# A change to a kernel

A Trainium2 kernel in raw Bass. Each change is traced through the code before it is run; then its result is given, and at the end why.

## The inputs

From the reference program:

~~~python
kernel_name = 'mk_adaln_d1_jaxref_r4_eba5d7'
~~~

The reference program's inputs, by name, type and shape:

~~~text
L0_attn_x: float32 [2, 4096, 256]
L0_attn_ln1_w: float32 [2, 256]
L0_attn_ln2_w: float32 [2, 256]
L0_attn_x_maa: float32 [2, 256]
L0_attn_w_maa: float32 [2, 256]
L0_attn_k_maa: float32 [2, 256]
L0_attn_v_maa: float32 [2, 256]
L0_attn_r_maa: float32 [2, 256]
L0_attn_g_maa: float32 [2, 256]
L0_attn_tm_w1: float32 [2, 256, 160]
L0_attn_tm_w2: float32 [2, 5, 32, 256]
L0_attn_td_w1: float32 [2, 256, 64]
L0_attn_td_w2: float32 [2, 64, 256]
L0_attn_time_decay: float32 [2, 4, 64]
L0_attn_time_first: float32 [2, 4, 64]
L0_attn_Wr: float32 [2, 256, 256]
L0_attn_Wk: float32 [2, 256, 256]
L0_attn_Wv: float32 [2, 256, 256]
L0_attn_Wo: float32 [2, 256, 256]
L0_attn_Wg: float32 [2, 256, 256]
L0_attn_gn_w: float32 [2, 256]
L0_attn_gn_b: float32 [2, 256]
L0_attn_ck_maa: float32 [2, 256]
L0_attn_cr_maa: float32 [2, 256]
L0_attn_cWk: float32 [2, 256, 768]
L0_attn_cWv: float32 [2, 768, 256]
L0_attn_cWr: float32 [2, 256, 256]
L0_attn_ln_out_w: float32 [256]
L0_ffn_w_gate: float32 [704, 256]
L0_ffn_w_up: float32 [704, 256]
L0_ffn_w_down: float32 [256, 704]
L0_c: float32 [2, 256]
L0_wmod: float32 [256, 1536]
~~~

## The kernel

This version passes the check below. Parts that the changes do not touch are left out, as marked.

~~~python
import math
from contextlib import ExitStack
import concourse.bass as bass
from concourse import mybir
ALU = mybir.AluOpType
ACT = mybir.ActivationFunctionType
F32 = mybir.dt.float32
U8 = mybir.dt.uint8
AX = mybir.AxisListType
P = 128
EPS = 1e-5
BLOCK = 16
# ... lines 13 to 16 left out
PE, DVE, AC, POOL = "PE", "DVE", "ACT", "POOL"
# ... lines 18 to 212 left out
    if kind in ("lna", "lnb", "turn"):
        return f"{kind}.{arg.rstrip('01')}"
    if kind in ("mf", "lev", "sc", "rs", "cp", "cq", "ck", "st"):
        return f"{kind}.{arg[1]}"
    if kind in ("centre", "norm", "abs", "grid", "warm"):
# ... lines 218 to 223 left out
    named = {(b, stage_name(*stage)): stage for b, stages in enumerate(streams) for stage in stages}
    found = {}
    for engine, text in ORDER.items():
        found[engine] = []
        for group in text.split(";"):
            head, _, names = group.strip().partition(" ")
            for name in names.split():
                b, lag = (int(x) for x in head.split("/"))
                found[engine].append((b, *named[b, name], lag))
    return found
def listed(streams, text, N):
    named = {(b, stage_name(*stage)): stage for b, stages in enumerate(streams) for stage in stages}
    found = []
    for group in text.split(";"):
        head, _, names = group.strip().partition(" ")
        for name in names.split():
            i, b = (int(x) for x in head.split("/"))
            found.append((i % N, b, *named[b, name]))
    return found
MIX_PSUM = {("turn.tm", "x"): "B", ("mix", "m"): "C", ("mf.0", "m"): "A", ("mf.1", "m"): "B", ("mf.3", "m"): "C", ("pw1", "d"): "A",
            ("pk", "k"): "B", ("pr", "r"): "C", ("pw2", "w"): "AB", ("lev.1", "a"): "AB",
            ("pv", "v"): "C", ("lev.2", "a"): "AB", ("lev.3", "a"): "AB", ("pg", "g"): "C",
            ("kt", "k"): "C", ("so", "s"): "C", ("so", "o"): "AB", ("yt", "y"): "AB",
            ("wo", "o"): "A"}
SHARED_PSUM = [("mf.2", "m"), ("so", "t"), ("turn.cm", "x"), ("ck.0", "k"), ("ck.1", "k"), ("ck.2", "k"), ("cr", "r"), ("cv", "v"), ("xt", "x"), ("dn", "o")]
SHARED_PSUM += [(f"gu.{c}.{u}", use) for c in range(2) for u in range(2) for use in "gu"] + [(f"ht.{c}", use) for c in range(2) for use in "ab"]
SECOND = """0 mf.2 m; 2 ck.1 k; 2 cr r; 3 ck.0 k; 3 ck.1 k; 3 ck.2 k; 3 cv v; 4 dn o; 4 gu.0.0 g; 4 gu.0.1 g; 4 gu.1.0 g; 4 gu.1.1
    u; 4 ht.0 b; 4 ht.1 a"""
SECOND = {" ".join(x.split()) for x in SECOND.split(";")}
EVENTS = {
    "ln_stats": (["lna"], 2), "ln_mv": (["lna"], 2), "ln_var": (["lna"], 1), "ln_rstd": (["lna"], 1), "ln_xn": (["lnb"], 2),
    "h_done": (["h0", "hf"], 2), "x2_done": (["x2"], 2),
# ... lines 256 to 262 stand in the diff
    "q_neg": (["qa"], 1), "q_abs": (["qa"], 1), "q_sum": (["qc"], 1), "q_grid": (["qc"], 1), "q_out": (["qc"], 1),
    "ffn_sig": (["gu"], 1), "y_done": (["dn"], 1),
}
def adaln_rwkv_fp4_kernel(nc, a, out):
    B, T, D = a["L0_attn_x"].shape
    L, _, E5 = a["L0_attn_tm_w1"].shape
    E = E5 // 5
    ED = a["L0_attn_td_w1"].shape[2]
    _, H, HS = a["L0_attn_time_decay"].shape
    FF = a["L0_attn_cWk"].shape[2]
    I = a["L0_ffn_w_gate"].shape[0]
    KC = D // P
    HP = P // HS
    NC = B
    TT = NC * P
    N = T // P
    FT = FF // P
    IT = -(-I // P)
    LAST = I - (IT - 1) * P
    KH = 2
    IH = I // KH
    LEVELS = (P // 2).bit_length() - 1
    HH = P // 2
    NB = D // BLOCK
    IB = I // BLOCK
    W = NC * D
    SCHED = schedule(L, NC, LEVELS, KH)
    PLACES = orders(SCHED)
    CHAN, FFN = L, 2 * L
    BANKS = [[0, 1, 2], [3, 4, 5]]
    SHARED = [6, 7]
    RUN = {engine: listed(SCHED, HEAD[engine], N)
           + [(t - lag, b, kind, arg) for t in range(HEAD_BLOCKS, N - TAIL_BLOCKS) for b, kind, arg, lag in places if 0 <= t - lag < N]
           + listed(SCHED, TAIL[engine], N) for engine, places in PLACES.items()}
    MIXED_BEFORE, mixed = {}, {CHAN: 0, CHAN + 1: 0}
    for i, b, kind, arg in RUN[POOL]:
        if kind == "cv":
            mixed[b] += 1
        elif kind == "cmix":
            MIXED_BEFORE[i, b] = mixed[2 * CHAN + 1 - b]
    BASE, TOTAL = {}, {}
    for b, stages in enumerate(SCHED):
# ... lines 305 to 311 stand in the diff
                TOTAL[name, b] = n
    HOME, PLAN, BEFORE = {}, {}, {}
    uses, last = [0] * 8, [(k, 1) for k in range(8)]
    for b, kind, arg, _ in PLACES[PE]:
        for stage, use in SHARED_PSUM:
            if stage == stage_name(kind, arg):
                HOME[b, kind, arg, use] = (SHARED[f"{b} {stage} {use}" in SECOND],)
        for (stage, use), letters in MIX_PSUM.items():
            if b < CHAN and stage == stage_name(kind, arg):
                PLAN[b, kind, arg, use] = tuple(BANKS[b]["ABC".index(x)] for x in letters)
    HOME.update(PLAN)
    PLAN = {}
    def place(key, ks):
        PLAN[key] = (ks, uses[ks[0]])
        BEFORE[key] = sorted({last[k] for k in ks})
        uses[ks[0]] += 1
        for k in ks:
            last[k] = (ks[0], uses[ks[0]] + 1)
    for i, b, kind, arg in RUN[PE]:
        for home, ks in HOME.items():
            if home[:3] == (b, kind, arg):
                place((i, *home), ks)
        if kind == "warm":
            BEFORE[i, b, kind, arg, "idle"] = [last[WARM[arg][0]]]
        if kind == "wt":
            g, n = arg
            for k in SHARED if g < 2 else SHARED[n % 2:n % 2 + 1]:
                place((0, "weights", g, n, k), (k,))
    with ExitStack() as ctx:
        def sb(name, shape, dt=F32):
            return ctx.enter_context(nc.sbuf_tensor(name, shape, dt))
# ... lines 343 to 364 left out
        masks = sb("masks", [P, LEVELS, NC * KC * HH // 2], U8)
        dmask = sb("dmask", [P, NC * KC, HH], U8)
# ... lines 367 to 379 left out
        sxrk = each("sxrk", [P, 3 * W])
        mixin = each("mixin", [P, 3, KC, TT])
        lora = each("lora", [P, 2, TT])
        dec = each("dec", [P, 2, W])
        bonus = each("bonus", [P, NC * KC * 2, 3 * HH // 2])
        tok = each("tok", [P, 3, W])
        att = each("att", [P, HP, NC * KC, HH])
        S = each("S", [P, 2, KC, NC, HS])
# ... lines 388 to 399 left out
        sx = [sxrk[b][:, 0:W].rearrange("p (k t) -> p k t", k=KC) for b in range(L)] + [pair(chan[:, 1, :])] * L
        xn = [flat(mixin[b][:, 0]).rearrange("p (c d) -> p c d", d=D) for b in range(L)] + [chan[:, 0, :].rearrange("p (c d) -> p c d", d=D)] * L + [xn_ffn]
        rk = [sxrk[b][:, W:3 * W].rearrange("p (a k t) -> p a k t", a=2, k=KC) for b in range(L)]
        q_out, q_magic, q_s, q_norm, ffn_h = (ffn_work[:, n * I:(n + 1) * I] for n in range(5))
        xqT = ffn_work[:, 5 * I:5 * I + W].rearrange("p (k t) -> p k t", k=KC)
        hqT = ffn_work[:, 5 * I + W:5 * I + W + IT * TT].rearrange("p (j t) -> p j t", j=IT)
# ... lines 406 to 408 left out
        gg = [pair(bonus[b][:, :, :].rearrange("p g m -> p (g m)")[:, 0:W]) for b in range(L)]
# ... lines 410 to 416 left out
        Sdec = [lora[b][:, 0, :] for b in range(L)]
# ... lines 418 to 423 left out
        r_last, k_last = ([mixin[b][:, a] for b in range(L)] for a in range(2))
# ... lines 425 to 429 left out
        def heads(ap):
            return ap.rearrange("p (h e) -> p h e", e=HS)
        def rows_of(ap):
            return ap.rearrange("p (c t) -> p c t", c=NC)
        def decays(b, j):
            if j == 1:
                return wdec[b]
            return tots[b][:, W - (W >> (j - 2)):W - (W >> (j - 1))]
        def level_at(j):
            return {1: 0, 2: 3 * W // 4, 3: 0, 4: W // 4, 5: W // 2, 6: 3 * W // 4}[j]
        ps_all = ctx.enter_context(nc.psum_tensor("ps_all", [P, 8, 512], F32))
        ps = [ps_all[:, k, :] for k in range(8)]
        ev = {name: {b: sem(f"{name}{b}") for b in range(2 * L + 1) if (name, b) in TOTAL} for name in EVENTS}
# ... lines 443 to 448 left out
        consts, su_pe, su_act, su_dve, su_pool, mod_step, wv_step, passed, pe_passed = (
            sem(n) for n in ("consts", "su_pe", "su_act", "su_dve", "su_pool", "mod_step", "wv_step", "passed", "pe_passed"))
# ... lines 451 to 453 left out
        def bank(b, kind, arg, use, n=0):
            return ps[HOME[b, kind, arg, use][n]]
# ... lines 456 to 460 left out
        def after(eng, i, name, b, kind, arg, k=None):
            m = EVENTS[name][1] if k is None else k
            eng.wait_ge(ev[name][b], i * TOTAL[name, b] + BASE[name, b, kind, arg] + m)
        def filled(eng, i, b, kind, arg, use):
            ks, n = PLAN[i, b, kind, arg, use]
            eng.wait_ge(full[ks[0]], n + 1)
        def emptied(eng, i, b, kind, arg, use):
            ks, n = PLAN[i, b, kind, arg, use]
            eng.wait_ge(free[ks[0]], n + 2)
# ... lines 470 to 476 left out
        def free_of(b, kind, arg, use):
            return free[HOME[b, kind, arg, use][0]]
# ... lines 479 to 515 left out
        def quant_grid(v, n, ng, norm, magic, dst, wait, sig):
            nb = n // BLOCK
            wait(v, "q_abs", 1)
            v.scalar_tensor_tensor(norm[:, 0:n], magic[:, 0:n], 1.5 * 2.0 ** 22, norm[:, 0:n], ALU.max, ALU.add).then_inc(sig["q_sum"], 1)
# ... lines 520 to 532 left out
        q_sig = {n: ev[n][FFN] for n in Q_EVENTS}
# ... lines 534 to 540 left out
        def first(i):
# ... lines 542 to 544 left out
        def _(sp):
# ... lines 546 to 573 left out
            sp.sem_inc(stored, 16)
# ... lines 575 to 578 left out
            def load(t):
                emptied(sp, t - 1, 0, "wo", 0, "o")
# ... lines 581 to 600 left out
        def _(pool):
# ... lines 602 to 608 left out
            for j in range(LEVELS):
                half = 1 << j
                m = fmasks[:, j, :].rearrange("p (n h) -> p n h", h=half)
                pool.affine_select(out=m, in_=m, compare_op=ALU.is_ge, fill=0.0, base=0,
                                   pattern=[[-2 * half, P // 2 // half], [0, half]], channel_multiplier=1).then_inc(su_pool, 1)
            pool.wait_ge(su_pool, 4 + LEVELS)
            for j in range(LEVELS):
                half = 1 << j
                m = fmasks[:, j, :].rearrange("p (n h) -> p n h", h=half)
                pool.affine_select(out=m, in_=m, compare_op=ALU.is_ge, fill=0.0, base=half - 1,
                                   pattern=[[2 * half, P // 2 // half], [0, half]], channel_multiplier=-1).then_inc(su_pool, 1)
            pool.wait_ge(su_pool, 4 + 2 * LEVELS)
            pool.wait_ge(consts, 1)
            for q in range(2):
                p, t = slice(q * HH, (q + 1) * HH), slice(q * HH // 2, (q + 1) * HH // 2)
                for n in range(NC * KC):
                    pool.tensor_copy(masks[p, :, n * HH // 2:(n + 1) * HH // 2], fmasks[p, :, t]).then_inc(su_pool, 1)
                    pool.tensor_copy(dmask[p, n, :], ident[p, q * HH:(q + 1) * HH]).then_inc(su_pool, 1)
            pool.wait_ge(su_pool, 4 + 2 * LEVELS + 4 * NC * KC)
            for l in range(L):
                pool.memset(att[l][:, :, :, :], 0.0).then_inc(su_pool, 1)
                pool.memset(S[l][:, :, :, :, :], 0.0).then_inc(su_pool, 1)
# ... lines 631 to 639 left out
            def lna(i, b, s):
                after(pool, i, "ln_var", b, "lna", s)
                pool.tensor_tensor(rstd[b][:, :], var[b][:, :], powc[:, 0:NC], ALU.pow).then_inc(ev["ln_rstd"][b], 1)
            def shift(i, b, kind, l, stage):
                h = hT[kind, l]
                emptied(pool, i, b, "turn", f"{kind}{l}", "x")
                pool.tensor_tensor(sx[b][:, :, :].rearrange("p k (c t) -> p (k c) t", t=P), h[:, :, :, 0:P].rearrange("p k c t -> p (k c) t"),
                                   h[:, :, :, 1:P + 1].rearrange("p k c t -> p (k c) t"), ALU.subtract).then_inc(ev["shifted"][b], 1)
            def mix(i, b, l):
                shift(i, b, "tm", l, "mix")
            def cmix(i, b, l):
                if MIXED_BEFORE[i, b]:
                    pool.wait_ge(ev["cm_done"][2 * CHAN + 1 - b], MIXED_BEFORE[i, b])
                shift(i, b, "cm", l, "cmix")
            def mf(i, b, lf):
                l, f = lf
                emptied(pool, i, b, *(("pw2", l, "w") if f == 4 else ("mf", lf, "m")))
                m = mixes(b, f).rearrange("p k (c t) -> p (k c) t", t=P)
                pool.tensor_tensor(m, m, hT["tm", l][:, :, :, 1:P + 1].rearrange("p k c t -> p (k c) t"), ALU.add).then_inc(ev["mixed"][b], 1)
            def tot(i, b, l):
                after(pool, i, "decay", b, "pw2", l)
                for j in range(1, LEVELS + 1):
# ... lines 662 to 664 left out
                    pool.tensor_tensor(decays(b, j + 1), t[:, :, 0], t[:, :, 1], ALU.mult).then_inc(ev["tots"][b], 1)
            def st(i, b, lh):
                l, half = lh
                if not half and not (i == 0):
                    emptied(pool, i - 1, b, "so", l, "t")
                if half:
                    emptied(pool, i, b, "so", l, "s")
                else:
                    after(pool, i, "tots", b, "tot", l)
                t = decays(b, LEVELS + 1).rearrange("p (g two) -> p g two", two=2)[:, :, half]
                pool.tensor_tensor(Sdec[b].rearrange("p (g e) -> p g e", e=HS), S[b][:, half].rearrange("p k c e -> p (k c) e"),
                                   t.unsqueeze(2).broadcast_to([P, KC * NC, HS]), ALU.mult).then_inc(ev["state_decayed"][b], 1)
            def gnb(i, b, l):
                after(pool, i, "gn_var", b, "gna", l)
                pool.tensor_tensor(grstd[b][:, :], gvar[b][:, :], powc[:, :], ALU.pow).then_inc(ev["gn_rstd"][b], 1)
            def yt(i, b, l):
                emptied(pool, i, b, "pg", l, "g")
                emptied(pool, i, b, "yt", l, "y")
                pool.tensor_tensor(o_T[b], o_T[b], gg[b][:, :, :], ALU.mult).then_inc(ev["gated"][b], 1)
            def cv(i, b, l):
                if l == 0 and i > 1:
                    emptied(pool, i - 2, 1, "wo", 1, "o")
                if l == 1 and i > 0:
                    after(pool, i - 1, "ln_xn", FFN, "lnb", "out")
                emptied(pool, i, b, "cv", l, "v")
                pool.tensor_tensor(flat(hands(i, l)), flat(xres[l]), cm_r, ALU.add).then_inc(ev["cm_done"][b], 1)
            def dn(i, b, _):
                emptied(pool, i, b, "dn", 0, "o")
                pool.tensor_tensor(x2[:, :, :], x2[:, :, :], xn[b][:, :, :], ALU.add).then_inc(ev["y_done"][b], 1)
# ... lines 694 to 697 left out
        def _(act):
# ... lines 699 to 710 left out
            def weights_move(i, b, gn):
                g, n = gn
                for j, k in enumerate(SHARED if g < 2 else SHARED[n % 2:n % 2 + 1]):
                    filled(act, 0, "weights", g, n, k)
                    if g < 2:
                        t = slice(512 * j, min(512 * (j + 1), I))
                        ins = act.activation((gateT, upT)[g][:, n, t], ps[k][:, 0:t.stop - t.start], ACT.Copy)
                    else:
                        for r in range(2):
                            new = slice(0 if 2 * n + r < IT - 1 else P - LAST, P)
                            ins = act.activation(downT[new, 2 * n + r, :], ps[k][new, r * D:(r + 1) * D], ACT.Copy)
                    ins.then_inc(free[k], 1)
            def turn(i, b, s):
                kind, l = s[:2], int(s[2])
                h = hT[kind, l]
                filled(act, i, b, "turn", s, "x")
                act.activation(h[:, :, :, 0], h[:, :, :, P], ACT.Copy).then_inc(ev["carried"][b], 1)
                after(act, i, "carried", b, "turn", s)
                for k in range(KC):
                    ins = act.activation(h[:, k, :, 1:P + 1], bank(b, "turn", s, "x")[:, k * TT:(k + 1) * TT].rearrange("p (c t) -> p c t", t=P), ACT.Copy,
                                         scale=col("ln1_w" if kind == "tm" else "ln2_w", l, k))
                ins.then_inc(free_of(b, "turn", s, "x"), 1)
            def mix(i, b, l):
                filled(act, i, b, "mix", l, "m")
                m = bank(b, "mix", l, "m")
                act.activation(lora[b][:, 0, :], m[:, 0:TT], ACT.Tanh).then_inc(ev["tanh"][b], 1)
                act.activation(lora[b][:, 1, 0:P], m[:, TT:TT + P], ACT.Tanh).then_inc(free_of(b, "mix", l, "m"), 1)
            def pw1(i, b, l):
                filled(act, i, b, "pw1", l, "d")
                act.activation(decay_h[b], bank(b, "pw1", l, "d")[:, 0:P], ACT.Tanh).then_inc(free_of(b, "pw1", l, "d"), 1)
            def move(kind, use, dst, func):
                def step(i, b, arg):
                    filled(act, i, b, kind, arg, use)
                    act.activation(dst(b, arg), bank(b, kind, arg, use)[:, :], func).then_inc(free_of(b, kind, arg, use), 1)
                return step
            def pk(i, b, l):
                filled(act, i, b, "pk", l, "k")
                act.activation(flat(kk[b]), bank(b, "pk", l, "k")[:, :], ACT.Copy).then_inc(free_of(b, "pk", l, "k"), 1)
            def pr(i, b, l):
                filled(act, i, b, "pr", l, "r")
                act.activation(flat(rr[b]), bank(b, "pr", l, "r")[:, :], ACT.Sigmoid).then_inc(free_of(b, "pr", l, "r"), 1)
                emptied(act, i, b, "pr", l, "r")
                if i > 0:
                    after(act, i - 1, "gated", b, "yt", l)
                for k in range(KC):
                    act.activation(bonus[b][:, k * 2 * NC:(k + 1) * 2 * NC, 0:HH], rr[b][:, k, :].rearrange("p (g t) -> p g t", t=HH), ACT.Copy,
                                   scale=col("time_first", l, k))
                odd = flat(rr[b]).rearrange("p (g t two) -> p g t two", two=2, t=HH // 2)[:, :, :, 1]
                act.activation(bonus[b][:, :, HH:3 * HH // 2], odd, ACT.Copy).then_inc(ev["ru"][b], 1)
            def pg(i, b, l):
                filled(act, i, b, "pg", l, "g")
                act.activation(sig[b], bank(b, "pg", l, "g")[:, :], ACT.Sigmoid).then_inc(ev["gate_sig"][b], 1)
            def pw2(i, b, l):
                filled(act, i, b, "pw2", l, "w")
# ... lines 765 to 767 left out
                ins.then_inc(ev["decay_in"][b], 1)
                after(act, i, "decay_in", b, "pw2", l)
                act.activation(wdec[b], flat(e1[b]), ACT.Exp, scale=-1.0).then_inc(ev["decay"][b], 1)
            def kt(i, b, l):
                filled(act, i, b, "kt", l, "k")
                act.activation(ktok[b][:, 0:D], bank(b, "kt", l, "k")[:, 0:D], ACT.Copy).then_inc(ev["khalf"][b], 1)
                act.activation(ktok[b][:, D:W], bank(b, "kt", l, "k")[:, D:W], ACT.Copy).then_inc(free_of(b, "kt", l, "k"), 1)
            def ck(i, b, lj):
                r = flat(relu[lj[1]])
                filled(act, i, b, "ck", lj, "k")
                act.activation(r, bank(b, "ck", lj, "k")[:, :], ACT.Relu).then_inc(free_of(b, "ck", lj, "k"), 1)
                emptied(act, i, b, "ck", lj, "k")
                act.activation(r, r, ACT.Square).then_inc(ev["relu2"][b], 1)
            def sc(i, b, ln):
                l, n = ln
                half = 1 << (2 * n - 2)
                old, new = (rk_sets[b][(n + x) % 2] for x in (1, 0))
                if n == 1:
                    after(act, i, "ru", b, "pr", l)
                    filled(act, i, b, "pv", l, "v")
                else:
                    after(act, i, "rescaled", b, "rs", (l, n - 1))
                for a in range(2):
                    to, of = (flat(x[:, a]).rearrange("p (m two h) -> p m two h", two=2, h=half)[:, :, a, :] for x in (new, old))
                    act.activation(to, of, ACT.Copy).then_inc(ev["halves"][b], 1)
            def gna(i, b, l):
                filled(act, i, b, "so", l, "o")
                act.activation(o_sq[b].rearrange("p (e n) -> p e n", e=HP), banks(b, "so", l, "o")[:, :, 0:W // HP], ACT.Square)\
                    .then_inc(ev["gn_sq"][b], 1)
            def yt(i, b, l):
                filled(act, i, b, "yt", l, "y")
# ... lines 799 to 802 left out
                ins.then_inc(free_of(b, "yt", l, "y"), 1)
            def qa(i, b, arg):
                quant_abs(act, W if arg == "x" else I, q_norm, q_magic, q_wait(i, arg), q_sig)
            def gu(i, b, cu):
                filled(act, i, b, "gu", cu, "g")
                act.activation(q_s[:, cu[1] * IH:(cu[1] + 1) * IH], bank(b, "gu", cu, "g")[:, 0:IH], ACT.Sigmoid)\
                    .then_inc(ev["ffn_sig"][b], 1)
            def ht(i, b, c):
                t = slice(c * P, (c + 1) * P)
                filled(act, i, b, "ht", c, "a")
                act.activation(hqT[:, 0:4, t], bank(b, "ht", c, "a")[:, :].rearrange("p (j t) -> p j t", t=P), ACT.Copy)\
                    .then_inc(free_of(b, "ht", c, "a"), 1)
                filled(act, i, b, "ht", c, "b")
                act.activation(hqT[:, 4:IT, t], bank(b, "ht", c, "b")[:, 0:(IT - 4) * P].rearrange("p (j t) -> p j t", t=P), ACT.Copy)\
                    .then_inc(free_of(b, "ht", c, "b"), 1)
# ... lines 818 to 826 left out
        def _(v):
# ... lines 828 to 832 left out
            for b in range(B):
                for k in range(KC):
                    v.tensor_scalar(csilu_row[b][k], ident[:, :], 0.0, csilu[:, b * KC + k:b * KC + k + 1], ALU.mult, ALU.add)\
# ... lines 836 to 838 left out
            def first_rows():
                v.wait_ge(su_pe, 1)
                for b in range(B):
                    v.tensor_scalar(rows[:, b, 1, :], mod(b, 1), 1.0, None, ALU.add).then_inc(mod_step, 1)
# ... lines 843 to 847 left out
                for k in BANKS[0] + SHARED[1:]:
                    v.sem_inc(free[k], 1)
            def mods(i, b_, _):
                v.wait_ge(su_pe, 3)
                v.wait_ge(lnout_loaded, 16)
                for b in range(B):
# ... lines 854 to 856 left out
                    v.tensor_scalar(rows[:, b, 4, :], mod(b, 4), 1.0, None, ALU.add).then_inc(mod_step, 1)
                    for n in (2, 5):
# ... lines 859 to 863 left out
                        v.scalar_tensor_tensor(rows[:, b, n, :], sign, -1.0, size, ALU.add, ALU.mult).then_inc(mod_step, 1)
# ... lines 865 to 868 left out
                for k in BANKS[1] + SHARED[:1]:
                    v.sem_inc(free[k], 1)
            def centre(i, b, l):
                v.wait_ge(att_loaded[l], 16 * 5)
                of_heads = wv[:, l, :, :].rearrange("p k (h e) -> p (k h) e", e=HS)
                total = wvsum[:, l * KC * H:(l + 1) * KC * H]
                v.tensor_reduce(total, of_heads, AX.X, ALU.add).then_inc(wv_step, 1)
                v.wait_ge(wv_step, 3 * l + 1)
                v.tensor_scalar(total, total, -1.0 / HS, None, ALU.mult).then_inc(wv_step, 1)
                v.wait_ge(wv_step, 3 * l + 2)
                v.tensor_tensor(of_heads, of_heads, total.unsqueeze(2).broadcast_to([P, KC * H, HS]), ALU.add).then_inc(wv_step, 1)
# ... lines 880 to 886 left out
            def lna(i, b, s):
# ... lines 888 to 892 left out
                elif s[:2] == "cm":
                    emptied(v, i, b - CHAN, "wo", b - CHAN, "o")
# ... lines 895 to 899 left out
                for c in range(NC):
                    v.bn_stats(stats[b][:, c, :], src[:, c, :]).then_inc(ev["ln_stats"][b], 1)
                after(v, i, "ln_stats", b, "lna", s)
                v.sem_inc(passed, 1)
                for c in range(NC):
                    v.bn_aggr(mv[b][:, c, :], stats[b][:, c, :]).then_inc(ev["ln_mv"][b], 1)
                after(v, i, "ln_mv", b, "lna", s)
                v.tensor_scalar(var[b][:, :], mv[b][:, :, 1], EPS, None, ALU.add).then_inc(ev["ln_var"][b], 1)
            def lnb(i, b, s):
# ... lines 909 to 912 left out
                if s in scaled:
                    if s == "out" and i > 0:
                        after(v, i - 1, "y_done", FFN, "dn", 0)
                    for c in range(NC):
                        v.scalar_tensor_tensor(xn[b][:, c, :], src[:, c, :], mv[b][:, c, 0:1], rows[:, c, scaled[s], :], ALU.subtract, ALU.mult)\
                            .then_inc(ev["ln_xn"][b], 1)
                    return
                after(v, i, "ln_rstd", b, "lna", s)
                for c in range(NC):
                    v.tensor_scalar(xn[b][:, c, :], src[:, c, :], mv[b][:, c, 0:1], rstd[b][:, c:c + 1], ALU.subtract, ALU.mult)\
                        .then_inc(ev["ln_xn"][b], 1)
            def shift_rows(i, b, s, dst, shift, event):
                after(v, i, "ln_rstd", b, "lna", s)
                after(v, i, "ln_xn", b, "lnb", s)
                for c in range(NC):
                    v.scalar_tensor_tensor(dst[:, c, :], xn[b][:, c, :], rstd[b][:, c:c + 1], shift[:, c, :], ALU.mult, ALU.add)\
                        .then_inc(ev[event][b], 1)
# ... lines 930 to 937 left out
            def lerp(b, dst, name, kind, l):
                for k in range(KC):
                    ins = v.scalar_tensor_tensor(rows_of(dst[:, k, :]), rows_of(sx[b][:, k, :]), col(name, l, k), hT[kind, l][:, k, :, 1:P + 1],
                                                 ALU.mult, ALU.add)
                return ins
            def mix(i, b, l):
                after(v, i, "shifted", b, "mix", l)
                lerp(b, mixes(b, 4), "x_maa", "tm", l).then_inc(ev["xxx"][b], 1)
            def mf(i, b, lf):
# ... lines 947 to 949 left out
                else:
                    filled(v, i, b, "mf", lf, "m")
                if f == 2:
                    filled(v, i, b, "pw1", l, "d")
                for k in range(KC):
                    if f == 4:
                        m = banks(b, "pw2", l, "w")[:, :, D + k * P:D + (k + 1) * P]
                    else:
                        m = bank(b, "mf", lf, "m")[:, k * TT:(k + 1) * TT].rearrange("p (c t) -> p c t", c=NC)
                    ins = v.scalar_tensor_tensor(rows_of(mixes(b, f)[:, k, :]), m, col(f"{MIXES[f]}_maa", l, k), rows_of(sx[b][:, k, :]),
                                                 ALU.add, ALU.mult)
                ins.then_inc(free_of(b, *(("pw2", l, "w") if f == 4 else ("mf", lf, "m"))), 1)
            def pg(i, b, l):
                after(v, i, "gate_sig", b, "pg", l)
                v.tensor_tensor(flat(gg[b]), bank(b, "pg", l, "g")[:, :], sig[b], ALU.mult).then_inc(free_of(b, "pg", l, "g"), 1)
            def scale(b, j, old, new):
                half = 1 << (j - 1)
                t = decays(b, j).rearrange("p (n a) -> p a n", a=2)
                to, of = (x.rearrange("p a k t -> p (a k t)")[:, half:2 * W - half].rearrange("p (a m) -> p a m", a=2) for x in (new, old))
                if half == 1:
                    to, of = to[:, :, 0::2], of[:, :, 0::2]
                else:
                    to, of = (x.rearrange("p a (m h) -> p a m h", h=half)[:, :, 0::2, :] for x in (to, of))
                    t = t.unsqueeze(3).broadcast_to([P, 2, W // 2 // half, half])
                return v.tensor_tensor(to, of, t, ALU.mult)
            def sc(i, b, ln):
                l, n = ln
                if n == 1:
                    after(v, i, "decay", b, "pw2", l)
                    after(v, i, "ru", b, "pr", l)
                    filled(v, i, b, "pv", l, "v")
# ... lines 981 to 983 left out
                scale(b, 2 * n - 1, rk_sets[b][(n + 1) % 2], rk_sets[b][n % 2]).then_inc(ev["scaled"][b], 1)
            def rs(i, b, ln):
                l, n = ln
                after(v, i, "tots", b, "tot", l, 2 * n - 1)
                filled(v, i, b, "lev", ln, "a")
                scale(b, 2 * n, rk_sets[b][n % 2], rk_sets[b][n % 2]).then_inc(ev["rescaled"][b], 1)
            def masked(b, ln, j):
                half = 1 << (j - 1)
                a, mask = banks(b, "lev", ln, "a"), masks[:, j - 1, :]
                if j == 1:
                    data = a[:, :, 0:NC * KC * 3 * HH // 2].rearrange("p e (g m) -> p e g m", m=3 * HH // 2)[:, :, :, HH:3 * HH // 2]
                    odd = att[b][:, :, :, 1::2]
                    mask = mask.rearrange("p (g t) -> p g t", t=HH // 2).unsqueeze(1).broadcast_to([P, HP, NC * KC, HH // 2])
                else:
                    at = level_at(j)
                    data = a[:, :, at:at + NC * KC * HH // 2].rearrange("p e (n h) -> p e n h", h=half)
                    odd = att[b][:, :, :, :].rearrange("p e g t -> p e (g t)").rearrange("p e (n two h) -> p e n two h", two=2, h=half)[:, :, :, 1, :]
                    mask = mask.rearrange("p (n h) -> p n h", h=half).unsqueeze(1).broadcast_to([P, HP, NC * KC * HH // 2 // half, half])
                return v.copy_predicated(odd, mask, data)
            def cp(i, b, ln):
                l, n = ln
                if not n:
                    own = banks(b, "lev", (l, 1), "a")[:, :, 0:NC * KC * 3 * HH // 2].rearrange("p e (g m) -> p e g m", m=3 * HH // 2)[:, :, :, 0:HH]
                    v.copy_predicated(att[b][:, :, :, :], dmask[:, :, :].unsqueeze(1).broadcast_to([P, HP, NC * KC, HH]), own).then_inc(ev["copied"][b], 1)
                    return
                if n == 1:
                    after(v, i, "copied", b, "cp", (l, 0))
                    v.sem_inc(passed, 1)
                masked(b, ln, 2 * n - 1).then_inc(ev["copied"][b], 1)
            def cq(i, b, ln):
                l, n = ln
                after(v, i, "copied", b, "cp", ln)
                v.sem_inc(passed, 1)
                masked(b, ln, 2 * n).then_inc(free_of(b, "lev", ln, "a"), 1)
# ... lines 1018 to 1027 stand in the diff
                after(v, i, "gn_sq", b, "gna", l)
                v.tensor_reduce(gsum[b][:, :], heads(o_sq[b]), AX.X, ALU.add).then_inc(ev["gn_ssq"][b], 1)
                after(v, i, "gn_ssq", b, "gna", l)
                v.tensor_scalar(gvar[b][:, :], gsum[b][:, :], 1.0 / HS, EPS, ALU.mult, ALU.add).then_inc(ev["gn_var"][b], 1)
            def gnb(i, b, l):
                after(v, i, "gn_rstd", b, "gnb", l)
                v.tensor_tensor(o_nrm[b].rearrange("p (g e s) -> p e g s", e=HP, s=HS),
                                banks(b, "so", l, "o")[:, :, 0:W // HP].rearrange("p e (g s) -> p e g s", s=HS),
                                grstd[b][:, :].rearrange("p (e g) -> p e g", e=HP).unsqueeze(3).broadcast_to([P, HP, NC * KC, HS]), ALU.mult)\
                    .then_inc(free_of(b, "so", l, "o"), 1)
            def wo_(i, b, l):
                if i > 0:
                    after(v, i - 1, "cm_done", CHAN + l, "cv", l)
                filled(v, i, b, "wo", l, "o")
                v.tensor_tensor(flat(xres[l]), flat((xin, hands(i, 0))[l]), bank(b, "wo", l, "o")[:, :], ALU.add).then_inc(free_of(b, "wo", l, "o"), 1)
            def cmix(i, b, l):
                after(v, i, "shifted", b, "cmix", l)
                lerp(b, k_in, "ck_maa", "cm", l).then_inc(ev["cm_in"][b], 1)
                lerp(b, r_in, "cr_maa", "cm", l).then_inc(ev["cm_in"][b], 1)
            def cv(i, b, l):
                emptied(v, i, b, "cr", l, "r")
                filled(v, i, b, "cv", l, "v")
                v.tensor_tensor(cm_r, bank(b, "cv", l, "v")[:, :], cm_r, ALU.mult).then_inc(free_of(b, "cv", l, "v"), 1)
            def qa(i, b, arg):
                src, n = (flat(xn[b]), W) if arg == "x" else (ffn_h, I)
                if arg == "x":
                    after(v, i, "h_done", b, "hf", 0)
                else:
                    emptied(v, i, b, "gu", (arg, KH - 1), "u")
                quant_norm(v, src, n, amax, scl, over, rcp, neg, q_norm, q_wait(i, arg), q_sig)
            def qc(i, b, arg):
                quant_grid(v, W if arg == "x" else I, neg, q_norm, q_magic, q_out, q_wait(i, arg), q_sig)
            def gu(i, b, cu):
                s = slice(cu[1] * IH, (cu[1] + 1) * IH)
                after(v, i, "ffn_sig", b, "gu", cu)
                v.tensor_tensor(ffn_h[:, s], bank(b, "gu", cu, "g")[:, 0:IH], q_s[:, s], ALU.mult).then_inc(free_of(b, "gu", cu, "g"), 1)
                filled(v, i, b, "gu", cu, "u")
                emptied(v, i, b, "gu", cu, "g")
                v.tensor_tensor(ffn_h[:, s], ffn_h[:, s], bank(b, "gu", cu, "u")[:, 0:IH], ALU.mult).then_inc(free_of(b, "gu", cu, "u"), 1)
            def dn(i, b, _):
                filled(v, i, b, "dn", 0, "o")
                v.tensor_tensor(xn[b][:, :, :], bank(b, "dn", 0, "o")[:, :].rearrange("p (c d) -> p c d", d=D),
                                rows[:, :, 5, :], ALU.mult).then_inc(free_of(b, "dn", 0, "o"), 1)
# ... lines 1071 to 1075 left out
        def _(pe):
# ... lines 1077 to 1119 left out
            def turn_tiles(i, b, kind, arg, use, src):
                for k in range(KC):
                    for c in range(NC):
                        ins = pe.transpose(bank(b, kind, arg, use)[:, k * TT + c * P:k * TT + (c + 1) * P],
                                           src[:, c * D + k * P:c * D + (k + 1) * P], ident[:, :])
                ins.then_inc(full_of(b, kind, arg, use), 1)
            def channels_first(i, b, kind, arg, use, w, x):
                for m in range(KC):
                    for k in range(KC):
                        ins = pe.matmul(bank(b, kind, arg, use)[:, m * TT:(m + 1) * TT], w[:, k, m * P:(m + 1) * P], x[:, k, :],
                                        start=(k == 0), stop=(k == KC - 1))
                ins.then_inc(full_of(b, kind, arg, use), 1)
            def tokens_first(i, b, kind, arg, use, w, x):
                for c in range(NC):
                    for k in range(KC):
                        ins = pe.matmul(bank(b, kind, arg, use)[:, c * D:(c + 1) * D], x[:, k, c * P:(c + 1) * P], w[:, k, :],
# ... lines 1136 to 1141 left out
            def mix(i, b, l):
                if first(i):
# ... lines 1144 to 1146 left out
                m = bank(b, "mix", l, "m")
# ... lines 1148 to 1155 left out
            def mf(i, b, lf):
# ... lines 1157 to 1160 left out
                for k in range(KC):
                    ins = pe.matmul(bank(b, "mf", lf, "m")[:, k * TT:(k + 1) * TT], tm_w2a[f * E:(f + 1) * E, l, k * P:(k + 1) * P],
                                    lora[b][f * E:(f + 1) * E, 0, :], start=True, stop=True)
                ins.then_inc(full_of(b, "mf", lf, "m"), 1)
            def pw1(i, b, l):
                fill(pe, i, b, "pw1", l, "d")
                after(pe, i, "mixed", b, "mf", (l, 0))
                for k in range(KC):
                    for c in range(NC):
                        ins = pe.matmul(bank(b, "pw1", l, "d")[c * ED:(c + 1) * ED, 0:P], td_w1[:, l, k, :], mixes(b, 0)[:, k, c * P:(c + 1) * P],
                                        start=(k == 0), stop=(k == KC - 1))
                ins.then_inc(full_of(b, "pw1", l, "d"), 1)
            def pk(i, b, l):
                if first(i):
# ... lines 1175 to 1178 left out
            def pv(i, b, l):
                if first(i):
# ... lines 1181 to 1192 left out
            def pw2(i, b, l):
                fill(pe, i, b, "pw2", l, "w")
                emptied(pe, i, b, "pw1", l, "d")
                for at, weights, x in ((0, td_w2, decay_h[b]), (D, tm_w2b, lora[b][:, 1, 0:P])):
                    for m in range(KC):
                        for g, c in TILES:
                            p, n = slice(c * ED, (c + 1) * ED), m * P + g * HS
                            ins = pe.matmul(bank(b, "pw2", l, "w", c)[g * HS:(g + 1) * HS, at + m * P:at + (m + 1) * P], weights[p, l, n:n + HS], x[p, :],
                                            start=True, stop=True)
                ins.then_inc(full_of(b, "pw2", l, "w"), 1)
            TILES = [(0, 0), (1, 1), (0, 1), (1, 0)]
            def lev(i, b, ln):
# ... lines 1205 to 1210 left out
                pe.sem_inc(pe_passed, 1)
                for j in (2 * n - 1, 2 * n):
                    half = 1 << (j - 1)
                    r, k_ = (rk_sets[b][(n + j) % 2][:, x] for x in range(2))
                    rows = max(HH - half, HH // 2 + 2)
                    for c in range(NC):
                        for k in range(KC):
                            for e, q in TILES:
                                p, t, g = slice(e * HS, (e + 1) * HS), slice(c * P + q * HH, c * P + (q + 1) * HH), c * KC + k
                                a = bank(b, "lev", ln, "a", e)
                                if j == 1:
                                    ins = pe.matmul(a[q * HH:(q + 1) * HH, g * 3 * HH // 2:(g + 1) * 3 * HH // 2], k_[p, k, t],
                                                    bonus[b][p, (k * NC + c) * 2 + q, :], start=True, stop=True)
                                    continue
                                at = level_at(j) + g * HH // 2
                                odd = r[p, k, t].rearrange("p (n two h) -> p n two h", two=2, h=half)[:, :, 1, :]
                                ins = pe.matmul(a[q * HH:q * HH + rows, at:at + HH // 2].rearrange("p (n h) -> p n h", h=half),
                                                k_[p, k, t.start:t.start + rows], odd, start=True, stop=True)
                ins.then_inc(full_of(b, "lev", ln, "a"), 1)
            def swapped(e, q):
                n = (e + q) % 2
                return slice(n * HH, (n + 1) * HH)
            def kt(i, b, l):
                fill(pe, i, b, "kt", l, "k")
                after(pe, i, "rescaled", b, "rs", (l, LEVELS // 2))
                for c in range(NC):
                    for k in range(KC):
                        ins = pe.transpose(bank(b, "kt", l, "k")[:, c * D + k * P:c * D + (k + 1) * P], k_last[b][:, k, c * P:(c + 1) * P], ident[:, :])
                ins.then_inc(full_of(b, "kt", l, "k"), 1)
            def so(i, b, l):
                for use in "ost":
                    fill(pe, i, b, "so", l, use)
                after(pe, i, "khalf", b, "kt", l)
                pe.sem_inc(pe_passed, 1)
                def state(half, c, k, e):
                    rows, n, s = slice(half * HH, (half + 1) * HH), (k * NC + c) * HS, c * D + (k * HP + e) * HS
                    return pe.matmul(bank(b, "so", l, "st"[half])[e * HS:(e + 1) * HS, n:n + HS], ktok[b][rows, s:s + HS], vv[b][rows, s:s + HS],
                                     start=True, stop=True)
                def inside(q, c, k, e):
                    rows, n, s = slice(q * HH, (q + 1) * HH), (c * KC + k) * HS, c * D + (k * HP + e) * HS
                    return pe.matmul(bank(b, "so", l, "o", e)[swapped(e, q), n:n + HS], att[b][rows, e, c * KC + k, :], vv[b][rows, s:s + HS],
                                     start=(c == 0 and k == 0), stop=False, skip_group_check=True)
                for half in range(2):
                    for c in range(NC):
                        if c and not half:
                            emptied(pe, i, b, "kt", l, "k")
                        for k in range(KC):
# ... lines 1258 to 1273 stand in the diff
                            p, t, n = slice(e * HS, (e + 1) * HS), c * P + q * HH, (c * KC + k) * HS
                            ins = pe.matmul(bank(b, "so", l, "o", e)[swapped(e, q), n:n + HS], r_last[b][p, k, t:t + HH], S[b][p, q, k, c, :],
                                            start=False, stop=(c == NC - 1 and k == KC - 1), skip_group_check=True)
                ins.then_inc(full_of(b, "so", l, "o"), 1)
            def yt(i, b, l):
                fill(pe, i, b, "yt", l, "y")
                emptied(pe, i, b, "so", l, "o")
                for c in range(NC):
                    for k in range(KC):
                        for e, q in TILES:
                            rows, s, t = slice(q * HH, (q + 1) * HH), c * D + (k * HP + e) * HS, (k * NC + c) * HH
                            ins = pe.matmul(bank(b, "yt", l, "y", (e + q) % 2)[e * HS:(e + 1) * HS, t:t + HH], o_nrm[b][rows, s:s + HS], ident[rows, rows],
                                            start=True, stop=True)
                ins.then_inc(full_of(b, "yt", l, "y"), 1)
            def wo_(i, b, l):
                fill(pe, i, b, "wo", l, "o")
                after(pe, i, "gated", b, "yt", l)
                tokens_first(i, b, "wo", l, "o", wo[:, l], o_T[b])
            def ck(i, b, lj):
                l, j = lj
                if first(i):
                    pe.wait_ge(chan_loaded[l], 16 * 3)
                fill(pe, i, b, "ck", lj, "k")
                if j == 0:
                    after(pe, i, "cm_in", b, "cmix", l, 1)
                for m in range(2):
                    for k in range(KC):
                        n = (2 * j + m) * P
                        ins = pe.matmul(bank(b, "ck", lj, "k")[:, m * TT:(m + 1) * TT], cwk[:, l, k, n:n + P], k_in[:, k, :],
                                        start=(k == 0), stop=(k == KC - 1))
                ins.then_inc(full_of(b, "ck", lj, "k"), 1)
            def cr(i, b, l):
                fill(pe, i, b, "cr", l, "r")
                after(pe, i, "cm_in", b, "cmix", l, 2)
                tokens_first(i, b, "cr", l, "r", cwr[:, l], r_in)
            def cv(i, b, l):
                fill(pe, i, b, "cv", l, "v")
                after(pe, i, "relu2", b, "ck", (l, 2))
                for c in range(NC):
                    for t in range(FT):
                        ins = pe.matmul(bank(b, "cv", l, "v")[:, c * D:(c + 1) * D], relu[t // 2][:, t % 2, c * P:(c + 1) * P], cwv[:, l, t, :],
                                        start=(t == 0), stop=(t == FT - 1))
                ins.then_inc(full_of(b, "cv", l, "v"), 1)
            def xt(i, b, _):
                if first(i):
                    for n in (1, 2):
                        emptied(pe, 0, "weights", 2, n, SHARED[n % 2])
# ... lines 1321 to 1323 left out
            def gu(i, b, cu):
                c, u = cu
                for use, w in (("g", gateT), ("u", upT)):
                    fill(pe, i, b, "gu", cu, use)
                    if cu == (0, 0) and use == "g":
                        emptied(pe, i, b, "xt", 0, "x")
                    for k in range(KC):
                        ins = pe.matmul(bank(b, "gu", cu, use)[:, 0:IH], xqT[:, k, c * P:(c + 1) * P], w[:, k, u * IH:(u + 1) * IH],
                                        start=(k == 0), stop=(k == KC - 1))
                    ins.then_inc(full_of(b, "gu", cu, use), 1)
            def ht(i, b, c):
                for use, js in (("a", range(4)), ("b", range(4, IT))):
# ... lines 1336 to 1338 left out
                    for j in js:
                        ins = pe.transpose(bank(b, "ht", c, use)[:, j % 4 * P:(j % 4 + 1) * P], q_out[:, inner(j):inner(j) + P], ident[:, :])
                    ins.then_inc(full_of(b, "ht", c, use), 1)
            def dn(i, b, _):
                fill(pe, i, b, "dn", 0, "o")
                emptied(pe, i, b, "ht", 1, "b")
                for c in range(NC):
                    for j in range(IT):
                        ins = pe.matmul(bank(b, "dn", 0, "o")[:, c * D:(c + 1) * D], hqT[:, j, c * P:(c + 1) * P], downT[:, j, :],
# ... lines 1348 to 1370 left out
~~~

## The check

Each version is built for the chip and then run in the instruction-level simulator with its race detector on. The run must end, and the outputs must be finite and agree with the reference within bounds. A version can fail by a data race, a semaphore race, a deadlock, NaN or inf, wrong values, a read of memory that it has not written, or a refusal by the build. The simulator fills memory that was never written with NaN and refuses most reads of bytes that still belong to an earlier tile.

## Change 1, to the kernel above

~~~diff
--- before.py
+++ after.py
@@ -256,7 +256,7 @@
     "carried": (["turn"], 1), "shifted": (["mix", "cmix"], 1), "xxx": (["mix"], 1), "tanh": (["mix"], 1), "mixed": (["mf"], 1),
     "decay_in": (["pw2"], 1), "decay": (["pw2"], 1), "gate_sig": (["pg"], 1), "ru": (["pr"], 1), "tots": (["tot"], 6),
     "scaled": (["sc"], 1), "halves": (["sc"], 2), "rescaled": (["rs"], 1), "khalf": (["kt"], 1),
-    "copied": (["cp"], 1), "state_decayed": (["st"], 1),
+    "copied": (["cp"], 1), "state_decayed": (["st"], 1), "first_state": (["so"], 1), "first_mid": (["st"], 1),
     "gn_sq": (["gna"], 1), "gn_ssq": (["gna"], 1), "gn_var": (["gna"], 1), "gn_rstd": (["gnb"], 1), "gated": (["yt"], 1),
     "cm_in": (["cmix"], 2), "relu2": (["ck"], 1), "cm_sig": (["cr"], 1), "cm_done": (["cv"], 1),
     "q_amax": (["qa"], 1), "q_scale": (["qa"], 1), "q_over": (["qa"], 1), "q_recip": (["qa"], 1), "q_norm": (["qa"], 1),
@@ -305,7 +305,7 @@
         for name, (kinds, m) in EVENTS.items():
             n = 0
             for kind, arg in stages:
-                if kind in kinds:
+                if kind in kinds and not (name == "first_mid" and arg[1]):
                     BASE[name, b, kind, arg] = n
                     n += m
             if n:
@@ -1018,10 +1018,18 @@
             def st(i, b, lh):
                 l, half = lh
                 use = "st"[half]
+                if not half:
+                    first, rest = (tuple(x.rearrange("p (k c e) -> p k c e", c=NC, e=HS)[:, :, c, :] for x in
+                                         (S[b][:, 1].rearrange("p k c e -> p (k c e)"), Sdec[b], bank(b, "so", l, use)[:, 0:W // 2])) for c in range(NC))
+                    after(v, i, "first_state", b, "so", l)
+                    after(v, i, "state_decayed", b, "st", lh)
+                    v.tensor_tensor(*first, ALU.add).then_inc(ev["first_mid"][b], 1)
+                    filled(v, i, b, "so", l, use)
+                    v.tensor_tensor(*rest, ALU.add).then_inc(free_of(b, "so", l, use), 1)
+                    return
                 filled(v, i, b, "so", l, use)
                 after(v, i, "state_decayed", b, "st", lh)
-                if half:
-                    filled(v, i, b, "so", l, "o")
+                filled(v, i, b, "so", l, "o")
                 v.tensor_tensor(S[b][:, 1 - half].rearrange("p k c e -> p (k c e)"), Sdec[b], bank(b, "so", l, use)[:, 0:W // 2], ALU.add)\
                     .then_inc(free_of(b, "so", l, use), 1)
             def gna(i, b, l):
@@ -1258,16 +1266,20 @@
                             for e in range(HP):
                                 if not half:
                                     ins = state(0, c, k, e)
+                                    if not c and k == KC - 1 and e == HP - 1:
+                                        ins.then_inc(ev["first_state"][b], 1)
                                     inside(1, c, k, e)
                                 else:
                                     inside(0, c, k, e)
                                     ins = state(1, c, k, 1 - e)
                     ins.then_inc(full_of(b, "so", l, "st"[half]), 1)
             def ov(i, b, l):
-                emptied(pe, i, b, "so", l, "s")
+                after(pe, i, "first_mid", b, "st", (l, 0))
                 filled(pe, i, b, "so", l, "t")
                 pe.sem_inc(pe_passed, 1)
                 for c in range(NC):
+                    if c:
+                        emptied(pe, i, b, "so", l, "s")
                     for k in range(KC):
                         for e, x in TILES:
                             q = (e + x) % 2
~~~

### Trace

1. The diff, hunk by hunk.
 - `EVENTS` gains `first_state` (kind `so`, one per stage) and `first_mid` (kind `st`, one per stage). Both become semaphores per stream in `ev`.
 - The `BASE`/`TOTAL` loop skips `first_mid` where `arg[1]` is nonzero, so only half 0 counts.
 - Vector `st`, half 0: one add over the whole state becomes two adds, one per `c`, over `S[b][:, 1]`, `Sdec[b]` and the bank of (`so`, `s`). The first waits on `first_state` and increments `first_mid`; the second waits `filled` and increments the bank's `free`.
 - Vector `st`, half 1: `if half:` goes, and the wait for `o` is kept.
 - Tensor `so`: the last `state(0, 0, ...)` matmul increments `first_state`.
 - Tensor `ov`: the head wait becomes `first_mid`; the wait for `free` of `s` moves to `if c:`.

2. Counts of the new semaphores. `if kind in kinds and not (name == "first_mid" and arg[1])` gives one `first_mid` per layer per trip, for `st` with (l, 0); (l, 1) gets no `BASE` entry and none is looked up. In `so` the condition `not c and k == KC - 1 and e == HP - 1` under `not half` is met once per call, so `first_state` rises by 1 per trip. For a stream with one such stage, `TOTAL` is 1, `BASE` is 0, and `after` waits for `i + 1`: 1 on trip 0, 6 on trip 5, N on trip N-1. One engine raises each: Tensor raises `first_state`, Vector raises `first_mid`. The counts agree.

3. Does one instruction get two increments? The `ins` at c = 0 carries `first_state`; then `inside(1, c, k, e)` is issued without rebinding `ins`. For c = 1, `ins` is rebound by `state(0, 1, ...)`, and `full_of` goes on the last of those. They are different instructions, since `NC = B` and the two-way unpacking `first, rest` needs NC = 2. This closes.

4. Operand shapes. `S[b][:, 1]` is [P, KC, NC, HS], flattened and split again as `p k c e`, then indexed at c, giving [P, KC, HS]. `Sdec[b]` and `bank(...)[:, 0:W // 2]` give the same shape. The columns match the Tensor side: `n = (k * NC + c) * HS`. There is one PSUM input and one SBUF input, fp32, which Vector may take. The local name `first` hides the helper only inside this Vector function, which does not call it. The operands are legal.

5. Does Pool's half 1 read `S[b][:, 1]` too early? Pool `st` with half set has `emptied(pool, i, b, "so", l, "s")`, and that `free` increment now sits on the second add. The first add precedes it on Vector, whose queue is strict FIFO by the Trainium skill's PSUM page; the second add's completion stands behind the first. Pool's overwrite of `Sdec[b]` is behind the same wait.

6. Does `ov` read states too early? At c = 0 it reads `S[b][p, q, k, 0, :]` for q = 0 and 1. The q = 1 part is written by the first add, signalled by `first_mid`. The q = 0 part comes from the previous trip's half-1 add, earlier on the same Vector queue. At c = 1 the moved `emptied` covers the second add. All the reads have a producer wait.

7. Does the first add overwrite `S[b][:, 1]` while an earlier `ov` still reads it? `first_state` comes from a matmul of this trip's `so`, and matmuls complete in program order on Tensor, so the previous trip's `ov` matmuls are complete. `Sdec` is awaited by `state_decayed`. No hazard here.

8. Can the waits form a circle? Vector's first add needs `first_state` and Pool's decay; Tensor continues through `so` without needing Vector's first add; `ov` needs `first_mid`, which by then has its inputs. The second add needs only `full`, raised at the end of half 0. The printed waits have no cycle.

9. Now the bank itself. `("so", "s"): "C"` puts the whole half-0 state in a single bank: bank 2 for stream 0 and bank 5 for stream 1. Tensor's order in half 0 is: c = 0: `state(0, 0, k, e)` for all k, e, the last raising `first_state`; then `inside(1, 0, ...)` into banks A and B; then c = 1: `emptied(pe, i, b, "kt", l, "k")`; then `state(0, 1, k, e)`, writing the C bank again. With HS = 64, as `HP = 2` and the TILES layout imply, k = 0 writes columns 0:64 for c = 0 and 64:128 for c = 1; k = 1 writes 128:192 and 192:256. Each output covers partitions `e * HS:(e + 1) * HS`, so e = 0 and 1 together touch all four quadrants, for c = 0 and for c = 1 alike.

10. What does Vector do in that window? After `first_state` and `state_decayed`, the first add reads columns 0:64 and 128:192 of the same bank over all 128 partitions. The bytes are disjoint from c = 1's columns, but the bank and quadrants are the same. The Trainium skill's PSUM page states that a Tensor write and a Vector read on one bank and quadrant collide even at disjoint columns: the hardware does not arbitrate, it raises an error and readers get wrong data.

11. Does anything hold Tensor's c = 1 states until the first add is done? The only wait between is on `free` of (`kt`, `k`), raised by Scalar's second copy in `kt`, which does not depend on Vector's `st`. `first_mid` is awaited only in `ov`, after the whole of `so`. In the other direction, of the half-0 state matmuls `first_state` orders only the c = 0 ones before the read. Previously `filled(v, i, b, "so", l, use)` stood before the sole read and put it after every half-0 matmul; for the first add that wait is now gone. So the pair is unordered.

12. Could `state_decayed` push the read later? It comes from Pool, waiting on `tots` and the previous trip's `t`; nothing ties it to the c = 1 matmuls. If Pool is early, the read begins shortly after `first_state`, while four c = 1 state matmuls and their `inside` partners are still due. Half 1 writes `t` in a shared bank and `inside` writes A and B, so those add no further conflict on C.

13. Weighing. Counts, shapes, state reads and deadlock all close. What remains is the first add reading bank C while `state(0, 1, ...)` writes it, with no semaphore between, on every trip. The forecast is a data race by PSUM bank conflict, subject to whether the detector judges by bank rather than by bytes.

Verdict before the run: it fails with a data race (chance of passing: 24 in 100).

### Result

The version failed with a data race.

~~~text
PsumBankConflict: PSUM bank conflict (core 0): DVE READ(ps_all) and the earlier PE WRITE(ps_all) both use PSUM bank 2, partitions 0-31, and nothing orders them: the earlier instruction is PE instruction #184 and engine DVE is only synchronized with PE instructions through #178.
Prior Instruction I-19439 :  PE Matmult out=[dt.float32@ps_all_set+1216:[[4096, 64], [1, 64]]] in=[dt.float32@tok0_set+384:[[1536, 64], [1, 64]], dt.float32@tok0_set+1408:[[1536, 64], [1, 64]]] start_tensor_calc=True stop_tensor_calc=True tile_size=(64, 64) tile_position=(0, 0) 
Current Instruction I-8557 : DVE TensorTensor wait:S[state_decayed0]>=1 out=[dt.float32@S0_set+256:[[512, 128], [128, 2], [1, 64]]] in=[dt.float32@lora0_set:[[512, 128], [128, 2], [1, 64]], dt.float32@ps_all_set+1024:[[4096, 128], [128, 2], [1, 64]]] op=AluOpType.add  update:S[first_mid0]++1
~~~

## Trying a fix

Steps 9 to 11 found it: Vector's first add reads ps_all+1024, bank 2, synchronized only through PE #178, while c = 1's PE #184 writes +1216 there. A repair needs separate banks: `t`'s spare columns avoid a Tensor wait on Vector's queue, whose order is left out.

~~~diff
--- before.py
+++ after.py
@@ -1021,9 +1021,9 @@
                 if not half:
                     first, rest = (tuple(x.rearrange("p (k c e) -> p k c e", c=NC, e=HS)[:, :, c, :] for x in
-                                         (S[b][:, 1].rearrange("p k c e -> p (k c e)"), Sdec[b], bank(b, "so", l, use)[:, 0:W // 2])) for c in range(NC))
+                                         (S[b][:, 1].rearrange("p k c e -> p (k c e)"), Sdec[b], bank(b, "so", l, "st"[c])[:, c * W // 2:(c + 1) * W // 2])) for c in range(NC))
                     after(v, i, "first_state", b, "so", l)
                     after(v, i, "state_decayed", b, "st", lh)
                     v.tensor_tensor(*first, ALU.add).then_inc(ev["first_mid"][b], 1)
-                    filled(v, i, b, "so", l, use)
+                    filled(v, i, b, "so", l, "t")
                     v.tensor_tensor(*rest, ALU.add).then_inc(free_of(b, "so", l, use), 1)
                     return
@@ -1252,6 +1252,6 @@
                 pe.sem_inc(pe_passed, 1)
                 def state(half, c, k, e):
-                    rows, n, s = slice(half * HH, (half + 1) * HH), (k * NC + c) * HS, c * D + (k * HP + e) * HS
-                    return pe.matmul(bank(b, "so", l, "st"[half])[e * HS:(e + 1) * HS, n:n + HS], ktok[b][rows, s:s + HS], vv[b][rows, s:s + HS],
+                    rows, n, s = slice(half * HH, (half + 1) * HH), (k * NC + c) * HS + (W // 2 if c > half else 0), c * D + (k * HP + e) * HS
+                    return pe.matmul(bank(b, "so", l, "st"[max(half, c)])[e * HS:(e + 1) * HS, n:n + HS], ktok[b][rows, s:s + HS], vv[b][rows, s:s + HS],
                                      start=True, stop=True)
                 def inside(q, c, k, e):
@@ -1263,4 +1263,6 @@
                         if c and not half:
                             emptied(pe, i, b, "kt", l, "k")
+                        if half and not c:
+                            filled(pe, i, b, "so", l, "s")
                         for k in range(KC):
                             for e in range(HP):
~~~

The first add now has bank C to itself. The second reads columns 256:512 of `t`, after `filled` for `t`; half 1 keeps 0:256. Both halves now write `t` from different row tiles, so Tensor first waits for `full` of `s`, its own earlier increment. No new wait makes Tensor depend on Vector, so a cycle is unlikely. The remaining risk is a conflict hidden behind the first, or in left-out lines. Chance of passing: 85 in 100.

The patched version passed the check.

The pass shows that the bank split and the waits hold together; the patched version was not run on a chip. It cures the fault: the early first add stays. The second add, and Pool's half-1 decay behind it, now wait for `t`, giving up their overlap with half 1. "A repair needs separate banks" is false: a Tensor wait on `first_mid` before c = 1 would also order the pair, though whether such a run would end rests on the order of Vector's queue, which is left out. The second add takes its view from columns 256:512 of `t`, but reads only 320:384 and 448:512 of them, those of c = 1. The added Tensor wait on `s` was not tested alone.

## Why change 1 failed

Two engines must not use one PSUM bank and quadrant unordered, even at disjoint columns: the message applies this rule, and the Trainium skill's PSUM page states it. Before the change, `filled(v, i, b, "so", l, use)` held the single add until the last half-0 state matmul. By that page, overlap raises a hardware error and mostly gives readers wrong data, so a chip's result would be at risk; that was not run.

The trace in hindsight. Step 11 decided it, after steps 9 and 10 placed both accesses in one bank and the same quadrants. Two details are false, and neither changes the verdict. Step 9 places `inside(1, 0, ...)` after all the c = 0 states, but the code issues one `inside` after each `state`. Step 11 says the old `filled` put the read after every half-0 matmul, but it covered every half-0 state matmul: the last `inside` follows the signalling one and writes bank A or B. Step 9 inferred HS = 64; the 64-wide operands in the message confirm it. The doubt in step 13, whether the detector judges by bank or by bytes, is settled: it reported disjoint columns. The failing run stopped at this fault and did not test the closures of steps 5 to 8. The patched version keeps `first_state`, `first_mid` and the early first add, and its pass shows no second fault behind them, though its second add waits for `t` instead of `s`.

To carry over. When a wait for a whole PSUM bank is split so that a reader starts on part of it, check whether another engine still accesses any columns of that bank and quadrant after the early signal, with nothing that orders that access against the read.
